# A change to a kernel

A Trainium2 kernel in raw Bass. Each change is traced through the code before it is run; then its result is given, and at the end why.

## The inputs

From the reference program:

~~~python
kernel_name = 'mk_sandwich_d1_jaxref_r8_84cd4a'
~~~

The reference program's inputs, by name, type and shape:

~~~text
L0_attn_x: float32 [8, 512, 128]
L0_attn_norm_g: float32 [128]
L0_attn_norm_b: float32 [128]
L0_attn_Wq: float32 [128, 1024]
L0_attn_Wkv: float32 [128, 2048]
L0_attn_q_scale: float32 [64]
L0_attn_k_scale: float32 [64]
L0_attn_null_kv: float32 [16, 4, 64]
L0_attn_Wout: float32 [1024, 128]
L0_ffn_weight: float32 [128, 128]
L0_ffn_bias: float32 [128]
~~~

## The kernel

This version passes the check below. Parts that the changes do not touch are left out, as marked.

~~~python
from contextlib import ExitStack
import concourse.bass as bass
from concourse import mybir
F32 = mybir.dt.float32
F32R = mybir.dt.float32r
ALU = mybir.AluOpType
ACT = mybir.ActivationFunctionType
AX = mybir.AxisListType
B, N, DIM = 8, 512, 128
H, DH, NNULL = 16, 64, 2
PAIRS = H // 2
TT = N // 128
KT = (N + NNULL + 127) // 128
KCOLS = KT * 128
GROUP = 16
PAD = 2 * KT + (KT - 1) * (128 // GROUP - 1)
MAX_ROW = PAD
SCALE = 8.0
KEYS = N + NNULL
BOUND = 64.0
DIST = 384 + N + NNULL
EPS = 1e-5
Q0 = [max(0, 128 * kt - NNULL) for kt in range(KT)]
QN = [N - q for q in Q0]
PCOL = [sum(QN[:kt]) for kt in range(KT)]
PW = sum(QN)
CHUNKS = [(0,), (1,), (2, 3, 4)]
NC = len(CHUNKS)
CW = [sum(QN[kt] for kt in c) for c in CHUNKS]
STEPS = range(PAIRS)
MIDDLE = {0: [("v0", 2)], 1: [("y", 0)], 2: [("v1", 0)], 3: [("v1", 2)], 4: [("v1", 4)], 5: [("xT", 1)], 6: [("xd", 0)],
          7: [("v0", 0)]}
LATE = {0: [("v0", 3)], 1: [("y", 1)], 2: [("v1", 1)], 3: [("v1", 3)], 4: [("xT", 0)], 6: [("f", 0)], 7: [("v0", 1)]}
END = {0: [("v0", 4)]}
def slot(table, u, first, last):
    uses = table.get(u, [])
    if first:
        uses = [("wd", 0) if k[0] == "xd" else k for k in uses if k[0] not in ("y", "f")]
    if last:
        uses = [k for k in uses if k[0] != "xT" and not (k[0] == "v0" and u == 7)]
    return uses
def group_of(u):
    return ("q", u + 2) if u % 2 == 0 else ("k", u + 3)
def step_of(what, v):
    return v - v % 2 - (2 if what == "q" else 3)
def bank_uses(first, last):
    a, b, c = [], [], []
    for u in STEPS:
# ... lines 49 to 59 left out
USES_PRO = [[("xT", 1), ("tok", 5), ("tok", 6), ("tok", 7)],
            [("null", 0), ("xT", 0)],
            [("kT", PAIRS), ("kT", PAIRS + 1), ("qT", PAIRS), ("v0", 0), ("v0", 1)]]
USES_TAIL = [[("xd", 0)], [("f", 0)], [("sum", PAIRS - 1)]]
TURN = 2
class Body:
    def __init__(self, b, first=False, last=False):
        self.b, self.first, self.last = b, first, last
        self.uses = bank_uses(first, last)
        if first:
            self.start, self.before = [len(u) for u in USES_PRO], USES_PRO
        else:
            self.start = [(b - 1) * len(loop) + (len(pro) + len(one)) for pro, one, loop in
                          zip(USES_PRO, bank_uses(True, False), bank_uses(False, False))]
            self.before = bank_uses(False, False)
        self.shift = PAIRS
    def _at(self, bank, key):
        if key in self.uses[bank]:
            return self.start[bank] + self.uses[bank].index(key)
        before = self.before[bank]
        return self.start[bank] - (len(before) - before.index((key[0], key[1] + self.shift)))
    def w(self, *key):
        bank = next(i for i, uses in enumerate(self.uses) if key in uses)
        return self._at(bank, key), bank
    def tok(self, u):
        return self._at(0, ("tok", u))
    def late(self, u):
        uses = [slot(LATE, s, self.first, self.last) + slot(END, s, self.first, self.last) for s in range(u)]
        return self.start[1] + sum(len(x) for x in uses)
    def n(self, *key):
        return self._at(TURN, key)
    def place(self, table, u):
        return slot(table, u, self.first, self.last)
    def ahead(self, v):
        return v < PAIRS or not self.last
    def behind(self, v):
        return v >= 0 or not self.first
    def pair(self, v):
        return self.b * PAIRS + v
class Prologue(Body):
    def __init__(self):
        self.b, self.first, self.last = -1, False, False
        self.uses, self.start = USES_PRO, [0] * 3
    def late(self, u):
        return len(USES_PRO[1])
class Tail(Body):
    def __init__(self):
        last = Body(B - 1, last=True)
        self.b, self.first, self.last = B - 1, False, True
        self.uses, self.before, self.shift = USES_TAIL, last.uses, 0
        self.start = [s + len(u) for s, u in zip(last.start, last.uses)]
def every_batch(eng, prologue, body, tail):
    prologue(Prologue())
    body(Body(0, first=True))
    with eng.Fori(1, B - 1) as b:
        body(Body(b))
    body(Body(B - 1, last=True))
    tail(Tail())
def wait_apart(eng, sem, value, carrier):
    eng.wait_ge(sem, value)
    if not isinstance(value, int):
        eng.sem_inc(carrier, 1)
DVE_STEPS_PRO, DVE_STEPS_FIRST, DVE_STEPS_LOOP = 20, 30, 58
def layer(nc, ins, out):
    (x, norm_g, norm_b, wq, wkv, q_scale, k_scale, null_kv, wout, weight, bias,
     c_ident, c_ones2, c_bias, c_krows, c_qrows, c_dist, c_slopes) = ins
    maxima = nc.dram_tensor("maxima", (B * PAIRS, 2, N), F32, kind="Internal").ap()
    with ExitStack() as ctx:
        def sb(name, shape, dt=F32):
            return ctx.enter_context(nc.sbuf_tensor(name, shape, dt))
        def split(name, shape):
            return [sb(f"{name}_{part}", shape, F32R) for part in ("hi", "lo")]
        def psum(name, shape):
            return ctx.enter_context(nc.psum_tensor(name, shape, F32))
        def sem(name):
            return ctx.enter_context(nc.semaphore(name))
# ... lines 136 to 139 left out
        w_q, w_k, w_v = (split(n, [128, H * DH]) for n in ("w_q", "w_k", "w_v"))
        wout_sb = sb("wout_sb", [128, PAIRS, DIM])
        wf_sb, wdT = sb("wf_sb", [128, 128]), sb("wdT", [128, 128])
# ... lines 143 to 151 left out
        var, lnv, rstd = sb("var", [128, TT]), sb("lnv", [128, TT]), sb("rstd", [128, TT])
        fstats, fmv = sb("fstats", [128, TT, 6]), sb("fmv", [128, TT, 2])
        fvar, flnv, frstd = sb("fvar", [128, TT]), sb("flnv", [128, TT]), sb("frstd", [128, TT])
        xln, xn = sb("xln", [128, TT, DIM]), sb("xn", [128, TT, DIM])
        xlnT = split("xlnT", [128, KCOLS])
# ... lines 157 to 161 left out
        v_sb = sb("v_sb", [128, KT, H * DH])
# ... lines 163 to 172 left out
        g_x, g_s, g_h, g_y = (sb(n, [128, N]) for n in ("g_x", "g_s", "g_h", "g_y"))
        scale_rows, large = sb("scale_rows", [1, 2 * DH]), sb("large", [1, 1])
        is_large = sb("is_large", [1, 1], mybir.dt.int32)
        def flat(t):
            return t[:].rearrange("p t d -> p (t d)")
        wd_sb, xd, xdT, xnT_f, out_sb = g_y[:, 0:128], g_y[:], flat(u_sb), flat(tmp), g_s
# ... lines 179 to 201 left out
        var_ready, rstd_ready, var_ln = sem("var_ready"), sem("rstd_ready"), sem("var_ln")
        fvar_ready, frstd_ready, fvar_ln = sem("fvar_ready"), sem("frstd_ready"), sem("fvar_ln")
        normed = sem("normed")
        xd_ready, out_ready = sem("xd_ready"), sem("out_ready")
        null_in, null_ln, null_r_ready = sem("null_in"), sem("null_ln"), sem("null_r_ready")
        wd_ready, null_ready = sem("wd_ready"), sem("null_ready")
# ... lines 208 to 222 left out
        S_LOADS = 8
        S_ROUNDS = B * PAIRS
        S_STEPS = 31
        def each_pair(eng, one):
            with eng.Fori(0, B) as b:
                with eng.Fori(0, PAIRS) as u:
                    one(b, u, b * PAIRS + u)
        def if_large(eng, search):
            eng.wait_ge(large_found, 1)
            flag = eng.value_load(is_large[0:1, 0:1])
            with eng.If(flag > 0):
                search()
            return flag
        N_CONST, N_LATE, N_ROWS = 8, 4, 6
        HALF = [slice(0, DH), slice(DH, 128)]
        BIAS = [slice(0, PAD + 1), slice(DH, DH + PAD + 1)]
# ... lines 239 to 243 left out
            def one(t, b):
                return t[bass.ds(b, 1)].rearrange("b p t d -> p (b t) d")
# ... lines 246 to 285 left out
            def store(b):
                sp.dma_start(one(out_t, b), out_sb[:].rearrange("p (t d) -> p t d", d=DIM)).then_inc(out_stored, 16)
            def load_x1(b):
                sp.dma_start(x1[:], one(x_t, b)).then_inc(x1_loaded, 16)
            def prologue(c):
                load_x1(0)
            def body(c):
                if not c.last:
                    sp.wait_ge(normed, c.b * 2 + 1)
                    sp.dma_start(x_in[:], one(x_t, c.b + 1)).then_inc(x_loaded, 16)
                if not c.first:
                    sp.wait_ge(out_ready, c.b)
                    store(c.b - 1)
                    load_x1(c.b)
            def tail(c):
                sp.wait_ge(out_ready, B)
                store(B - 1)
                sp.wait_ge(out_stored, 16 * B)
# ... lines 304 to 337 left out
            def add_first(c, u):
                if c.behind(u - 2):
                    pool.wait_ge(work_filled[TURN], c.n("sum", u - 2) + 1)
                for half in range(2):
                    p, a = probs[u % 2][half], added[u % 2][half]
                    pool.wait_ge(masked_early, c.pair(u) * 2 + half + 1)
                    pool.tensor_tensor(a[:], p[:, Q0[1]:N], p[:, PCOL[1]:PCOL[1] + QN[1]], ALU.add).then_inc(adding, 1)
            def add_rest(c, u):
                for half in range(2):
                    p, a = probs[u % 2][half], added[u % 2][half]
                    pool.wait_ge(masked, c.pair(u) * 2 + half + 1)
                    for kt in range(2, KT):
                        at = Q0[kt] - Q0[1]
                        pool.wait_ge(adding, c.pair(u) * 6 + half * 2 + kt)
                        pool.tensor_tensor(a[:, at:], a[:, at:], p[:, PCOL[kt]:PCOL[kt] + QN[kt]], ALU.add) \
                            .then_inc(adding if kt < KT - 1 else summed, 1)
            def search():
                pool.wait_ge(s_stored, S_ROUNDS * 32)
                pool.wait_ge(rows_in, 16 * N_ROWS)
            large_flag = if_large(pool, search)
            def set_rows(c, v):
                if not isinstance(c, Prologue):
                    wait_apart(pool, scored, (c.pair(v) - 1) * 2 * NC, pool_waited)
                with pool.If(large_flag > 0):
                    for half in range(2):
                        row = DH * half + MAX_ROW
                        pool.dma_start(q_rows[v % 2][row:row + 1, :], maxima[bass.ds(c.pair(v), 1), half]).then_inc(max_in, 16)
                    wait_apart(pool, max_in, c.pair(v) * 32 + 32, pool_waited)
                pool.sem_inc(rows_set, 1)
            def prologue(c):
                set_rows(c, PAIRS)
            def body(c):
                for u in STEPS:
                    if c.behind(u - 1):
                        mask(c, u - 1, 2)
                        add_rest(c, u - 1)
                    mask(c, u, 0)
                    if c.ahead(u + 1):
                        set_rows(c, u + 1)
                    mask(c, u, 1)
                    add_first(c, u)
            def tail(c):
                mask(c, PAIRS - 1, 2)
                add_rest(c, PAIRS - 1)
            every_batch(pool, prologue, body, tail)
        @block.scalar
        def _(act):
# ... lines 385 to 401 left out
            def exps(c, u, j):
                p0, v = PCOL[CHUNKS[j][0]], u % PAIRS
                for half in range(2):
                    k = (u * NC + j) * 2 + half
                    act.wait_ge(scored, c.b * (PAIRS * 2 * NC) + k + 1)
                    if j == 0 and half == 0 and c.behind(u - 2):
                        act.wait_ge(work_filled[TURN], c.n("sum", u - 2) + 1)
                    act.activation(probs[v % 2][half][:, p0:p0 + CW[j]], ps_scores[:, k % 4, 0:CW[j]], ACT.Exp,
                                   bias=key_bias[:, 2 * v + half:2 * v + half + 1]).then_inc(exped, 1)
            def squares(c, u):
                act.wait_ge(work_filled[0], c.tok(u) + 1)
                act.activation(sq[:], ps_work[:, 0:2, :], ACT.Square).then_inc(squared, 1)
            def roots(c, u):
                act.wait_ge(reduced, c.pair(u) + 4)
                act.activation(ln_ss[:], ss[:], ACT.Ln).then_inc(ss_ln, 1)
                act.wait_ge(ss_ln, c.pair(u) + 4)
                act.activation(r_tok[:], ln_ss[:], ACT.Exp, scale=-0.5).then_inc(rooted, 1)
            def root_sum(c, v):
                n = c.n("sum", v)
                act.wait_ge(work_filled[TURN], n + 1)
                act.activation(r_s[:], ps_work[:, TURN, :], ACT.Ln).then_inc(work_evacuated[TURN], 1)
                act.wait_ge(work_evacuated[TURN], n + 1)
                act.activation(r_s[:], r_s[:], ACT.Exp, scale=-1.0).then_inc(root_ready, 1)
            def high_q(c, v):
                act.wait_ge(work_filled[TURN], c.n("qT", v) + 1)
                if not isinstance(c, Prologue):
                    act.wait_ge(scored, (c.pair(v) - 1) * 2 * NC)
                act.activation(q_hi[v % 2][:], ps_work[:, TURN, :], ACT.Copy, scale=qk_scale[:, 0:1]).then_inc(q_high, 1)
            def high_k(c, v):
                act.wait_ge(work_filled[TURN], c.n("kT", v) + 1)
                act.activation(k_hi[:, v % PAIRS, NNULL:NNULL + N], ps_work[:, TURN, :], ACT.Copy).then_inc(k_high, 1)
            def rstd_of(ready, k, v, ln, ln_done, dst, done):
                act.wait_ge(ready, k + 1)
                act.activation(ln[:], v[:], ACT.Ln).then_inc(ln_done, 1)
                act.wait_ge(ln_done, k + 1)
                act.activation(dst[:], ln[:], ACT.Exp, scale=-0.5).then_inc(done, 1)
            def high_x(c, k):
                n, bank = c.w("xT", k)
                act.wait_ge(work_filled[bank], n + 1)
                if k == 0:
                    act.activation(xlnT[0][:, NNULL:NNULL + N], ps_work[:, bank, :], ACT.Copy).then_inc(x_high[0], 1)
                else:
                    act.activation(xnT_f, ps_work[:, bank, :], ACT.Identity, bias=b_sb[:, 0:1], scale=g_sb[:, 0:1]) \
                        .then_inc(work_evacuated[bank], 1)
                    act.wait_ge(work_evacuated[bank], n + 1)
                    act.activation(xnT[0][:], xnT_f, ACT.Copy).then_inc(x_high[1], 1)
            def evacuate_work(c, uses):
                for what, t in uses:
                    if what == "xT":
                        high_x(c, t)
                    if what in ("v0", "v1") and t > 0:
                        n, bank = c.w(what, t)
                        cols = slice(0, 512) if what == "v0" else slice(512, 1024)
                        act.wait_ge(work_filled[bank], n + 1)
                        act.activation(v_sb[:, t, cols], ps_work[:, bank, :], ACT.Copy).then_inc(work_evacuated[bank], 1)
            def split_weights(k, parts):
                act.wait_ge(weights_in[k], 16)
                act.activation(parts[0][:], w_in[:, k, :], ACT.Copy).then_inc(w_high, 1)
# ... lines 460 to 484 left out
                evacuate_work(c, [("v0", 1)])
            def body(c):
                for u in STEPS:
                    if c.behind(u - 1):
                        exps(c, u - 1, 2)
                    if c.ahead(u + 1):
                        high_q(c, u + 1)
                    if c.ahead(group_of(u)[1]):
                        squares(c, u)
                    exps(c, u, 0)
                    if c.ahead(group_of(u)[1]):
                        roots(c, u)
                    if c.ahead(u + 2):
                        high_k(c, u + 2)
                    exps(c, u, 1)
                    if c.behind(u - 1):
                        root_sum(c, u - 1)
                    evacuate_work(c, c.place(MIDDLE, u))
                    if u in (1, 2) and not c.last:
                        rstd_of(var_ready, (c.b + 1) * 2 + u - 1, var, lnv, var_ln, rstd, rstd_ready)
                    if u in (2, 3, 7) and not c.first:
                        rstd_of(fvar_ready, (c.b - 1) * 3 + (2, 3, 7).index(u), fvar, flnv, fvar_ln, frstd, frstd_ready)
                    if u == 4 and not c.last:
                        evacuate_work(c, c.place(LATE, u))
            def tail(c):
                exps(c, PAIRS - 1, 2)
                root_sum(c, PAIRS - 1)
                for k in range(3):
                    rstd_of(fvar_ready, (B - 1) * 3 + k, fvar, flnv, fvar_ln, frstd, frstd_ready)
            every_batch(act, prologue, body, tail)
        @block.tensor
        def _(pe):
            def search():
                def one_pair(b, u, i):
                    pe.wait_ge(s_turn, i + 1)
                    for k, src in enumerate((xln, xn)):
                        for t in range(TT):
                            mm = pe.transpose(ps_work[:, k, 128 * t:128 * t + 128], src[:, t, :], ident[:])
                    mm.then_inc(s_turned, 1)
                    pe.wait_ge(s_features, i + 1)
                    pe.matmul(ps_work[:, 0, :], s_wq, s_xnT, start=True, stop=True)
                    pe.matmul(ps_work[:, 1, :], s_wk, s_xT, start=True, stop=True).then_inc(s_projected, 1)
                    pe.wait_ge(s_squares, i + 1)
                    pe.matmul(ps_work[:, 2, :], ones2[:], s_qr, start=True, stop=True)
                    pe.matmul(ps_heads[:], ones2[:], s_kr[:, NNULL:NNULL + N], start=True, stop=True)
                    pe.matmul(ps_work[:, 0, 0:NNULL], ones2[:], s_kr[:, 0:NNULL], start=True, stop=True).then_inc(s_summed, 1)
                    pe.wait_ge(s_operands, i + 1)
                    for half in range(2):
                        for t in range(TT):
# ... lines 534 to 539 left out
                            pe.matmul(ps_scores[:, at + 1, 0:NNULL], q, s_k[HALF[half], N:N + NNULL],
                                      start=True, stop=True).then_inc(s_scored, 1)
                pe.wait_ge(consts_in, 16 * N_CONST)
                each_pair(pe, one_pair)
            if_large(pe, search)
            def use_work(c, *key):
                n, bank = c.w(*key)
                if not (isinstance(n, int) and n < 1):
                    pe.wait_ge(work_evacuated[bank], n)
                return ps_work[:, bank, :]
            def filled(c, *key):
                return work_filled[c.w(*key)[1]]
            def product(out_, a, b_):
                pe.matmul(out_, a[0], b_[0], start=True, stop=False)
                pe.matmul(out_, a[0], b_[1], start=False, stop=False)
                return pe.matmul(out_, a[1], b_[0], start=False, stop=True)
            def project(c, u):
# ... lines 557 to 559 left out
                if isinstance(c, Prologue) and u < 7:
                    pe.wait_ge(w_low, 1 if what == "k" else 2)
                use_work(c, "tok", u)
                pe.wait_ge(work_evacuated[1], c.late(u))
                for t in range(TT):
                    at = lead + 128 * t
                    o = ps_work[:, t // 2, 256 * (t % 2):256 * (t % 2) + 256]
                    mm = product(o, [x_[:, at:at + 128] for x_ in src], [w[:, cols] for w in weights])
                mm.then_inc(work_filled[0], 1)
            def turn(c, what, v):
                src, col = (qn if what == "qT" else kn), 128 * (v % 2)
                pe.wait_ge(work_evacuated[0], c.tok(step_of(what[0], v)) + 1)
                transposes(use_work(c, what, v), lambda t: src[:, t, col:col + 128], work_filled[TURN])
            def scores(c, u, j):
# ... lines 574 to 580 left out
                for kt in CHUNKS[j]:
# ... lines 582 to 586 left out
                    for n, (kk, qq, rows) in enumerate(parts):
                        for half in range(2):
                            o = ps_scores[0:end - 128 * kt, (k + half) % 4, at:at + QN[kt]]
                            mm = pe.matmul(o, kk[rows[half], :], qq[u % 2][rows[half], Q0[kt]:],
                                           start=(n == 0), stop=(n == len(parts) - 1))
                            if kt == CHUNKS[j][-1] and n == len(parts) - 1:
                                mm.then_inc(scored, 1)
                    at += QN[kt]
            def weigh(c, u):
                k = c.pair(u)
                pe.wait_ge(masked, 2 * k + 2)
                if c.behind(u - 1):
                    pe.wait_ge(headed, k)
                for kt in range(KT):
                    for half in range(2):
                        h0 = DH * (2 * (u % PAIRS) + half)
                        mm = pe.matmul(ps_heads[HALF[half], Q0[kt]:], v_sb[:, kt, h0:h0 + DH],
                                       probs[u % 2][half][:, PCOL[kt]:PCOL[kt] + QN[kt]],
                                       start=(kt == 0), stop=(kt == KT - 1))
                mm.then_inc(weighted, 1)
            def sums(c, u):
                o = use_work(c, "sum", u)
                pe.wait_ge(summed, c.pair(u) * 2 + 2)
                for half in range(2):
                    pe.matmul(o[HALF[half], 0:Q0[1]], ones[:], probs[u % 2][half][:, 0:Q0[1]], start=True, stop=True)
                for half in range(2):
                    mm = pe.matmul(o[HALF[half], Q0[1]:], ones[:], added[u % 2][half][:], start=True, stop=True)
                mm.then_inc(work_filled[TURN], 1)
            def value_tile(c, half, t):
                o = use_work(c, f"v{half}", t)
                product(o, [p[:, 128 * t:128 * t + 128] for p in xlnT],
                        [w[:, 512 * half:512 * half + 512] for w in w_v]).then_inc(filled(c, f"v{half}", t), 1)
            def transposes(o, src, done):
                for t in range(TT):
                    mm = pe.transpose(o[:, 128 * t:128 * t + 128], src(t), ident[:])
                mm.then_inc(done, 1)
            def turn_x(c, b, k):
                src = (xln, xn)[k]
                pe.wait_ge(normed, b * 2 + k + 1)
                transposes(use_work(c, "xT", k), lambda t: src[:, t, :], filled(c, "xT", k))
            def x_turned(c):
                pe.wait_ge(xn_split, c.b + 2)
            def add_out(o, t, pairs):
                for v in pairs:
                    mm = pe.matmul(o, heads[:, v, 128 * t:128 * t + 128], wout_sb[:, v, :],
                                   start=(v == 0), stop=(v == PAIRS - 1))
                return mm
            def project_out(c, k):
                pe.wait_ge(headed, c.pair(0))
                o = use_work(c, "y", k)
                for i in range(2):
                    mm = add_out(o[:, 128 * i:128 * i + 128], 2 * k + i, range(PAIRS))
                mm.then_inc(filled(c, "y", k), 1)
            def turn_xd(c, b):
                pe.wait_ge(xd_ready, b + 1)
                transposes(use_work(c, "xd", 0), lambda t: xd[:, 128 * t:128 * t + 128], filled(c, "xd", 0))
            def linear(c):
                o = use_work(c, "f", 0)
                pe.wait_ge(work_evacuated[0], c.w("xd", 0)[0] + 1)
                for t in range(TT):
                    mm = pe.matmul(o[:, 128 * t:128 * t + 128], xdT[:, 128 * t:128 * t + 128], wdT[:],
                                   start=True, stop=True)
                mm.then_inc(filled(c, "f", 0), 1)
            def prologue(c):
                pe.wait_ge(consts_in, 16 * N_CONST)
                o = use_work(c, "null", 0)
                pe.wait_ge(null_ready, 1)
                pe.matmul(o[:, 0:PAIRS * NNULL], ones2[:], null_sq[:].rearrange("p u n -> p (u n)"),
                          start=True, stop=True).then_inc(work_filled[1], 1)
                turn_x(c, 0, 0)
                turn_x(c, 0, 1)
# ... lines 658 to 664 left out
                pe.wait_ge(w_low, 3)
                value_tile(c, 0, 0)
                value_tile(c, 0, 1)
                pe.wait_ge(rows_in, 16 * N_ROWS)
                pe.wait_ge(wout_in, 16)
                pe.wait_ge(late_in, 16 * N_LATE)
            def fill(c, uses):
                for what, t in uses:
                    if what == "v0":
                        value_tile(c, 0, t)
                    if what == "v1":
                        value_tile(c, 1, t)
                    if what == "y":
                        project_out(c, t)
                    if what == "xd":
                        turn_xd(c, c.b - 1)
                    if what == "wd":
                        pe.wait_ge(wd_ready, 1)
                        pe.transpose(use_work(c, "wd", 0)[:, 0:128], wd_sb, ident[:]).then_inc(work_filled[0], 1)
                    if what == "f":
                        linear(c)
                    if what == "xT":
                        turn_x(c, c.b + 1, t)
            def body(c):
                for u in STEPS:
# ... lines 690 to 708 left out
            def tail(c):
                pe.wait_ge(exped, B * PAIRS * 2 * NC)
                pe.wait_ge(headed, c.pair(PAIRS - 2))
                for t in range(TT):
                    add_out(ps_scores[:, t, 0:DIM], t, range(PAIRS - 2))
                weigh(c, PAIRS - 1)
                sums(c, PAIRS - 1)
                pe.wait_ge(headed, c.pair(PAIRS - 1))
                for t in range(TT):
                    add_out(ps_scores[:, t, 0:DIM], t, [PAIRS - 2])
                pe.wait_ge(headed, c.pair(PAIRS))
                for t in range(TT):
                    mm = add_out(ps_scores[:, t, 0:DIM], t, [PAIRS - 1])
                mm.then_inc(y_summed, 1)
                turn_xd(c, B - 1)
                linear(c)
            every_batch(pe, prologue, body, tail)
        @block.vector
        def _(dve):
            own = Steps(dve, step, dve_waited)
            stepped, settle = own.stepped, own.settle
            def fetch(c, *key):
                n, bank = c.w(*key)
                dve.wait_ge(work_filled[bank], n + 1)
                return ps_work[:, bank, :]
            dve.wait_ge(scales_in, 32)
            dve.tensor_tensor(scale_rows[:, 0:DH], scale_rows[:, 0:DH], scale_rows[:, DH:2 * DH], ALU.mult).then_inc(found, 1)
            dve.wait_ge(found, 1)
            dve.tensor_reduce(large[:], scale_rows[:, 0:DH], AX.X, ALU.max, apply_absolute_value=True).then_inc(found, 1)
            dve.wait_ge(found, 2)
            dve.tensor_scalar(is_large[:], large[:], BOUND / SCALE, None, ALU.is_gt).then_inc(large_found, 1)
            def search():
                sown = Steps(dve, s_step, dve_waited)
                def sdo(ins_):
                    sown.stepped(ins_)
                    sown.settle(apart=True)
                def one_pair(b, u, i):
# ... lines 746 to 772 left out
                    sdo(dve.tensor_scalar(s_q, s_q, qk_scale[:, 0:1], None, ALU.mult))
                    dve.scalar_tensor_tensor(s_k, s_kr, 1e12, s_k, ALU.min, ALU.mult).then_inc(s_operands, 1)
                    dve.wait_ge(s_dist_in, 16)
                    for half in range(2):
# ... lines 777 to 795 left out
            if_large(dve, search)
            def evacuated(c, *key):
                return work_evacuated[c.w(*key)[1]]
            def layer_stats(src, st, agg, v, ready):
                for t in range(TT):
                    stepped(dve.bn_stats(st[:, t, :], src(t)))
                settle(apart=True)
                for t in range(TT):
                    stepped(dve.bn_aggr(agg[:, t, :], st[:, t, :]))
                settle()
                dve.tensor_scalar(v[:], agg[:, :, 1], EPS, None, ALU.add).then_inc(ready, 1)
            def standardise(dst, src, agg, r):
                for t in range(TT):
                    last = dve.tensor_scalar(dst[:, t, :], src[:, t, :], agg[:, t, 0:1], r[:, t:t + 1],
                                             ALU.subtract, ALU.mult)
                return last
            def prep_stats(b):
                dve.wait_ge(x_loaded, b * 16 + 16)
                layer_stats(lambda t: x_in[:, t, :], stats, mv, var, var_ready)
            def prep_xln(b):
                dve.wait_ge(rstd_ready, b * 2 + 1)
                standardise(xln, x_in, mv, rstd).then_inc(normed, 1)
                dve.wait_ge(normed, b * 2 + 1)
                layer_stats(lambda t: xln[:, t, :], stats, mv, var, var_ready)
            def prep_xn(b):
                dve.wait_ge(rstd_ready, b * 2 + 2)
                standardise(xn, xln, mv, rstd).then_inc(normed, 1)
            def evacuate_x(c, k):
                mid = slice(NNULL, NNULL + N)
                if k == 0:
                    src = fetch(c, "xT", 0)
                    dve.wait_ge(x_high[0], c.b + 2)
                    dve.tensor_tensor(xlnT[1][:, mid], src, xlnT[0][:, mid], ALU.subtract).then_inc(evacuated(c, "xT", k), 1)
                else:
                    dve.wait_ge(x_high[1], c.b + 2)
                    dve.tensor_tensor(xnT[1][:], xnT_f, xnT[0][:], ALU.subtract).then_inc(xn_split, 1)
            def evacuate_v(c, half, t):
                cols = slice(512 * half, 512 * half + 512)
                src = fetch(c, f"v{half}", t)
                if t == 0:
                    ins_ = dve.tensor_tensor(v_sb[:, 0, cols], src, null_v[:, cols], ALU.add)
                else:
                    ins_ = dve.tensor_copy(v_sb[:, t, cols], src)
                ins_.then_inc(evacuated(c, f"v{half}", t), 1)
            def reduce_squares(c, u):
                dve.wait_ge(squared, c.pair(u) + 4)
                dve.tensor_reduce(ss[:], sq[:].rearrange("p w (g d) -> p (w g) d", d=DH), AX.X, ALU.add).then_inc(reduced, 1)
            def normalise(c, u):
                what, v = group_of(u)
                fetch(c, "tok", u)
                dve.wait_ge(rooted, c.pair(u) + 4)
                if u == 7 or not isinstance(c, Prologue):
                    dve.wait_ge(work_filled[TURN], c.n(what + "T", v - 1) + 1)
                dst = qn if what == "q" else kn
                dve.scalar_tensor_tensor(dst[:].rearrange("p t (g d) -> p (t g) d", d=DH),
                                         r_tok[:].rearrange("p (g d) -> p g d", d=1).to_broadcast([128, 4 * TT, DH]), 1e12,
                                         ps_work[:, 0:2, :].rearrange("p w (g d) -> p (w g) d", d=DH), ALU.min, ALU.mult) \
                    .then_inc(work_evacuated[0], 1)
            def split_k(c, v):
                u = v % PAIRS
                mid = slice(NNULL, NNULL + N)
                src = fetch(c, "kT", v)
                dve.wait_ge(k_high, c.pair(v) + 1)
                dve.tensor_tensor(k_lo[:, u, mid], src, k_hi[:, u, mid], ALU.subtract).then_inc(work_evacuated[TURN], 1)
            def split_q(c, v):
                s = v % 2
                src = fetch(c, "qT", v)
                dve.wait_ge(q_high, c.pair(v) + 1)
                dve.scalar_tensor_tensor(q_lo[s][:], src, qk_scale[:, 0:1], q_hi[s][:],
                                         ALU.mult, ALU.subtract).then_inc(work_evacuated[TURN], 1)
            def finish_heads(c, u):
                dve.wait_ge(root_ready, c.pair(u) + 1)
                dve.wait_ge(weighted, c.pair(u) + 1)
                dve.tensor_tensor(heads[:, u % PAIRS, :], ps_heads[:, :], r_s[:], ALU.mult).then_inc(headed, 1)
            def quantise_scale(src, width):
                nb = width // 32
                stepped(dve.tensor_reduce(amax[:, 0:nb], blocks(src), AX.X, ALU.max, apply_absolute_value=True))
                settle()
                stepped(dve.tensor_scalar(scl[:, 0:nb], amax[:, 0:nb], 1 / 7.5, 1e-30, ALU.mult, ALU.max))
                settle()
                stepped(dve.reciprocal(rscl[:, 0:nb], scl[:, 0:nb]))
                settle()
                stepped(dve.tensor_tensor(blocks(g_x[:, 0:width]), blocks(src), spread(rscl[:, 0:nb], nb), ALU.mult))
                settle()
            def quantise_step(width):
                gx, gs, gh, gy = (g[:, 0:width] for g in (g_x, g_s, g_h, g_y))
                stepped(dve.tensor_tensor(gs, gx, gx, ALU.mult))
                settle()
                stepped(dve.tensor_scalar(gh, gs, 4.0, 1 / 16, ALU.is_ge, ALU.mult))
                stepped(dve.tensor_scalar(gy, gs, 16.0, 2 / 16, ALU.is_ge, ALU.mult))
                settle()
                stepped(dve.scalar_tensor_tensor(gh, gh, 1 / 16, gy, ALU.add, ALU.add))
                settle()
            def quantise_round(width):
                gx, gs, gh, gy = (g[:, 0:width] for g in (g_x, g_s, g_h, g_y))
                stepped(dve.scalar_tensor_tensor(gs, gh, 1.5 * 2 ** 24, gx, ALU.mult, ALU.add))
                settle()
                stepped(dve.scalar_tensor_tensor(gy, gh, -1.5 * 2 ** 24, gs, ALU.mult, ALU.add))
                settle()
                stepped(dve.tensor_tensor(gs, gy, gx, ALU.subtract))
                settle()
            def quantise_ties(width, done):
                nb = width // 32
                gx, gs, gh, gy = (g[:, 0:width] for g in (g_x, g_s, g_h, g_y))
                stepped(dve.tensor_tensor(gs, gs, gh, ALU.is_equal))
                settle()
                stepped(dve.tensor_tensor(gs, gs, gh, ALU.mult))
                settle()
                stepped(dve.scalar_tensor_tensor(gy, gs, -2.0, gy, ALU.mult, ALU.add))
                settle()
                dve.tensor_tensor(blocks(gy), blocks(gy), spread(scl[:, 0:nb], nb), ALU.mult).then_inc(done, 1)
            def blocks(a):
                return a.rearrange("p (a e) -> p a e", e=32)
            def spread(a, nb):
                return a.rearrange("p (a e) -> p a e", e=1).to_broadcast([128, nb, 32])
            def finish_y(c, k):
                src = fetch(c, "y", k)
                dve.tensor_copy(flat(y_sb)[:, 256 * k:256 * k + 256], src[:, 0:256]).then_inc(evacuated(c, "y", k), 1)
                if k == 1:
                    for i in range(2):
                        n, bank = c.w("y", i)
                        dve.wait_ge(work_evacuated[bank], n + 1)
                    layer_stats(lambda t: y_sb[:, t, :], fstats, fmv, fvar, fvar_ready)
            def finish_x1(b, y=y_sb):
                dve.wait_ge(frstd_ready, b * 3 + 1)
                stepped(standardise(tmp, y, fmv, frstd))
                dve.wait_ge(x1_loaded, b * 16 + 16)
                settle()
                stepped(dve.tensor_tensor(x1[:], tmp[:], x1[:], ALU.add))
                settle()
                layer_stats(lambda t: x1[:, t, :], fstats, fmv, fvar, fvar_ready)
            def start_xd(b):
                dve.wait_ge(frstd_ready, b * 3 + 2)
                stepped(standardise(u_sb, x1, fmv, frstd))
                settle()
                if not (isinstance(b, int) and b == 0):
                    dve.wait_ge(out_stored, 16 * b)
                quantise_scale(flat(u_sb), N)
            def finish_f(c):
                n, bank = c.w("f", 0)
                dve.tensor_tensor(y_sb[:], fetch(c, "f", 0).rearrange("p (t d) -> p t d", d=DIM),
                                  bias_sb[:].rearrange("p (a d) -> p a d", a=1).to_broadcast([128, TT, DIM]),
                                  ALU.add).then_inc(work_evacuated[bank], 1)
                dve.wait_ge(work_evacuated[bank], n + 1)
                layer_stats(lambda t: y_sb[:, t, :], fstats, fmv, fvar, fvar_ready)
            def finish_out(b):
                dve.wait_ge(frstd_ready, b * 3 + 3)
                stepped(standardise(tmp, y_sb, fmv, frstd))
                settle()
                dve.tensor_tensor(out_sb[:], flat(tmp), flat(x1), ALU.add).then_inc(out_ready, 1)
            def evacuate(c, uses, shared=False):
                for what, t in uses:
                    if what in ("v0", "v1") and (t == 0 or not shared):
                        evacuate_v(c, int(what[1]), t)
                    if what == "y":
                        finish_y(c, t)
                    if what == "xd":
                        dve.tensor_copy(xdT, fetch(c, "xd", 0)).then_inc(evacuated(c, "xd", 0), 1)
                    if what == "wd":
                        dve.tensor_copy(wdT[:], fetch(c, "wd", 0)[:, 0:128]).then_inc(evacuated(c, "wd", 0), 1)
                    if what == "f":
                        finish_f(c)
                    if what == "xT":
                        evacuate_x(c, t)
            def low_weights(k, parts):
                dve.wait_ge(w_high, k + 1)
                dve.tensor_tensor(parts[1][:], w_in[:, k, :], parts[0][:], ALU.subtract).then_inc(w_low, 1)
# ... lines 963 to 1000 left out
            def body(c):
                own.start(DVE_STEPS_PRO if c.first else (c.b - 1) * DVE_STEPS_LOOP + (DVE_STEPS_PRO + DVE_STEPS_FIRST))
                for u in STEPS:
                    if c.behind(u - 2):
                        finish_heads(c, u - 2)
                    if c.ahead(u + 1):
                        split_q(c, u + 1)
                    if c.ahead(group_of(u)[1]):
                        reduce_squares(c, u)
                        normalise(c, u)
                    if c.ahead(u + 2):
                        split_k(c, u + 2)
                    if not c.last:
                        if u == 1:
                            prep_stats(c.b + 1)
                        if u == 2:
                            prep_xln(c.b + 1)
                    if c.first:
                        if u == 4:
                            quantise_scale(wf_sb[:], 128)
                        if u == 5:
                            quantise_round(128)
                    if not c.first:
                        if u == 3:
                            finish_x1(c.b - 1)
                        if u == 4:
                            start_xd(c.b - 1)
                        if u == 5:
                            quantise_round(N)
                    evacuate(c, c.place(MIDDLE, u), True)
                    evacuate(c, c.place(LATE, u))
                    if not c.last and u == 2:
                        prep_xn(c.b + 1)
                    if u == 4:
                        quantise_step(128 if c.first else N)
                    if u == 5 and c.first:
                        quantise_ties(128, wd_ready)
                    elif u == 5:
                        quantise_ties(N, xd_ready)
                    evacuate(c, c.place(END, u))
                if not c.first:
                    finish_out(c.b - 1)
                if c.first:
                    own.check(DVE_STEPS_FIRST)
                elif not c.last:
                    own.check(DVE_STEPS_LOOP)
            def tail(c):
                finish_heads(c, PAIRS - 2)
                finish_heads(c, PAIRS - 1)
                dve.wait_ge(y_summed, 1)
                y = ps_scores[:, :, 0:DIM]
                layer_stats(lambda t: y[:, t, :], fstats, fmv, fvar, fvar_ready)
                finish_x1(B - 1, y)
                start_xd(B - 1)
                quantise_step(N)
                quantise_round(N)
                quantise_ties(N, xd_ready)
                evacuate(c, [("xd", 0)])
                finish_f(c)
                finish_out(B - 1)
            every_batch(dve, prologue, body, tail)
    return nc
class Steps:
    def __init__(self, eng, sem, carrier):
        self.carrier = carrier
        self.eng, self.sem, self.base, self.k = eng, sem, 0, 0
    def start(self, base):
        self.base, self.k = base, 0
    def stepped(self, ins):
        self.k += 1
        ins.then_inc(self.sem, 1)
    def settle(self, apart=False):
        if apart:
            wait_apart(self.eng, self.sem, self.base + self.k, self.carrier)
        else:
            self.eng.wait_ge(self.sem, self.base + self.k)
    def check(self, said):
        assert self.k == said, f"{self.k} steps, not {said}"
_INS = ["L0_attn_x", "L0_attn_norm_g", "L0_attn_norm_b", "L0_attn_Wq", "L0_attn_Wkv", "L0_attn_q_scale",
# ... lines 1080 to 1088 left out
    keys = np.arange(N + NNULL)
# ... lines 1090 to 1093 left out
    for kt in range(KT):
# ... lines 1095 to 1098 left out
    for kt in range(KT - 1):
# ... lines 1100 to 1114 left out
def kernel(**inputs):
# ... lines 1116 to 1122 left out
    for name, a in named:
        arrays[f"in_{name}_dram"] = a
        args.append(nc.dram_tensor(f"in_{name}_dram", a.shape, _mybir.dt.from_np(a.dtype), kind="ExternalInput").ap())
    out = nc.dram_tensor("out_dram", (B, N, DIM), F32, kind="ExternalOutput").ap()
# ... lines 1127 to 1130 left out
~~~

## The check

Each version is built for the chip and then run in the instruction-level simulator with its race detector on. The run must end, and the outputs must be finite and agree with the reference within bounds. A version can fail by a data race, a semaphore race, a deadlock, NaN or inf, wrong values, a read of memory that it has not written, or a refusal by the build. The simulator fills memory that was never written with NaN and refuses most reads of bytes that still belong to an earlier tile.

## Change 1, to the kernel above

~~~diff
--- before.py
+++ after.py
@@ -28,10 +28,10 @@
 NC = len(CHUNKS)
 CW = [sum(QN[kt] for kt in c) for c in CHUNKS]
 STEPS = range(PAIRS)
-MIDDLE = {0: [("v0", 2)], 1: [("y", 0)], 2: [("v1", 0)], 3: [("v1", 2)], 4: [("v1", 4)], 5: [("xT", 1)], 6: [("xd", 0)],
+MIDDLE = {0: [("v0", 2)], 1: [("y", 0)], 2: [("v1", 0)], 3: [("v1", 2)], 4: [("xT", 0)], 6: [("xd", 0)],
           7: [("v0", 0)]}
-LATE = {0: [("v0", 3)], 1: [("y", 1)], 2: [("v1", 1)], 3: [("v1", 3)], 4: [("xT", 0)], 6: [("f", 0)], 7: [("v0", 1)]}
-END = {0: [("v0", 4)]}
+LATE = {0: [("v0", 3)], 1: [("y", 1)], 2: [("v1", 1)], 3: [("v1", 3)], 4: [("xT", 1)], 6: [("f", 0)], 7: [("v0", 1)]}
+END = {0: [("v4", 0)]}
 def slot(table, u, first, last):
     uses = table.get(u, [])
     if first:
@@ -494,18 +494,17 @@
                     exps(c, u, 0)
                     if c.ahead(group_of(u)[1]):
                         roots(c, u)
+                    if u in (2, 3, 7) and not c.first:
+                        rstd_of(fvar_ready, (c.b - 1) * 3 + (2, 3, 7).index(u), fvar, flnv, fvar_ln, frstd, frstd_ready)
                     if c.ahead(u + 2):
                         high_k(c, u + 2)
                     exps(c, u, 1)
                     if c.behind(u - 1):
                         root_sum(c, u - 1)
                     evacuate_work(c, c.place(MIDDLE, u))
-                    if u in (1, 2) and not c.last:
-                        rstd_of(var_ready, (c.b + 1) * 2 + u - 1, var, lnv, var_ln, rstd, rstd_ready)
-                    if u in (2, 3, 7) and not c.first:
-                        rstd_of(fvar_ready, (c.b - 1) * 3 + (2, 3, 7).index(u), fvar, flnv, fvar_ln, frstd, frstd_ready)
-                    if u == 4 and not c.last:
-                        evacuate_work(c, c.place(LATE, u))
+                    evacuate_work(c, c.place(LATE, u))
+                    if u in (0, 1) and not c.last:
+                        rstd_of(var_ready, (c.b + 1) * 2 + u, var, lnv, var_ln, rstd, rstd_ready)
             def tail(c):
                 exps(c, PAIRS - 1, 2)
                 root_sum(c, PAIRS - 1)
@@ -600,6 +599,7 @@
                 for kt in range(KT):
                     for half in range(2):
                         h0 = DH * (2 * (u % PAIRS) + half)
+                        keys = min(128, KEYS - 128 * kt)
                         mm = pe.matmul(ps_heads[HALF[half], Q0[kt]:], v_sb[:, kt, h0:h0 + DH],
                                        probs[u % 2][half][:, PCOL[kt]:PCOL[kt] + QN[kt]],
                                        start=(kt == 0), stop=(kt == KT - 1))
@@ -616,6 +616,13 @@
                 o = use_work(c, f"v{half}", t)
                 product(o, [p[:, 128 * t:128 * t + 128] for p in xlnT],
                         [w[:, 512 * half:512 * half + 512] for w in w_v]).then_inc(filled(c, f"v{half}", t), 1)
+            def value_end(c):
+                o = use_work(c, "v4", 0)
+                for n, (x_, w) in enumerate(((xlnT[0], w_v[0]), (xlnT[0], w_v[1]), (xlnT[1], w_v[0]))):
+                    for half in range(2):
+                        mm = pe.matmul(o[HALF[half], :], x_[:, N:N + DH].bitcast(F32),
+                                       w[:, 512 * half:512 * half + 512].bitcast(F32), start=(n == 0), stop=(n == 2))
+                mm.then_inc(filled(c, "v4", 0), 1)
             def transposes(o, src, done):
                 for t in range(TT):
                     mm = pe.transpose(o[:, 128 * t:128 * t + 128], src(t), ident[:])
@@ -674,6 +681,8 @@
                         value_tile(c, 0, t)
                     if what == "v1":
                         value_tile(c, 1, t)
+                    if what == "v4":
+                        value_end(c)
                     if what == "y":
                         project_out(c, t)
                     if what == "xd":
@@ -837,6 +846,12 @@
                 else:
                     ins_ = dve.tensor_copy(v_sb[:, t, cols], src)
                 ins_.then_inc(evacuated(c, f"v{half}", t), 1)
+            def evacuate_end(c):
+                src = fetch(c, "v4", 0)
+                for half in range(2):
+                    ins_ = dve.tensor_copy(v_sb[0:KEYS - N, KT - 1, 512 * half:512 * half + 512],
+                                           src[DH * half:DH * half + KEYS - N, :])
+                ins_.then_inc(evacuated(c, "v4", 0), 1)
             def reduce_squares(c, u):
                 dve.wait_ge(squared, c.pair(u) + 4)
                 dve.tensor_reduce(ss[:], sq[:].rearrange("p w (g d) -> p (w g) d", d=DH), AX.X, ALU.add).then_inc(reduced, 1)
@@ -894,13 +909,15 @@
                 settle()
                 stepped(dve.tensor_tensor(gs, gy, gx, ALU.subtract))
                 settle()
-            def quantise_ties(width, done):
-                nb = width // 32
+            def quantise_ties(width):
                 gx, gs, gh, gy = (g[:, 0:width] for g in (g_x, g_s, g_h, g_y))
                 stepped(dve.tensor_tensor(gs, gs, gh, ALU.is_equal))
                 settle()
                 stepped(dve.tensor_tensor(gs, gs, gh, ALU.mult))
                 settle()
+            def quantise_end(width, done):
+                nb = width // 32
+                gs, gy = g_s[:, 0:width], g_y[:, 0:width]
                 stepped(dve.scalar_tensor_tensor(gy, gs, -2.0, gy, ALU.mult, ALU.add))
                 settle()
                 dve.tensor_tensor(blocks(gy), blocks(gy), spread(scl[:, 0:nb], nb), ALU.mult).then_inc(done, 1)
@@ -947,6 +964,8 @@
                 for what, t in uses:
                     if what in ("v0", "v1") and (t == 0 or not shared):
                         evacuate_v(c, int(what[1]), t)
+                    if what == "v4":
+                        evacuate_end(c)
                     if what == "y":
                         finish_y(c, t)
                     if what == "xd":
@@ -1011,33 +1030,30 @@
                     if c.ahead(u + 2):
                         split_k(c, u + 2)
                     if not c.last:
+                        if u == 0:
+                            prep_stats(c.b + 1)
                         if u == 1:
-                            prep_stats(c.b + 1)
+                            prep_xln(c.b + 1)
+                    if not c.first:
                         if u == 2:
-                            prep_xln(c.b + 1)
-                    if c.first:
-                        if u == 4:
-                            quantise_scale(wf_sb[:], 128)
-                        if u == 5:
-                            quantise_round(128)
-                    if not c.first:
+                            finish_x1(c.b - 1)
                         if u == 3:
-                            finish_x1(c.b - 1)
-                        if u == 4:
                             start_xd(c.b - 1)
-                        if u == 5:
-                            quantise_round(N)
+                    elif u == 3:
+                        quantise_scale(wf_sb[:], 128)
+                    width = 128 if c.first else N
+                    if u == 4:
+                        quantise_step(width)
+                    if u == 5:
+                        quantise_round(width)
+                        quantise_ties(width)
+                    if u == 6:
+                        quantise_end(width, wd_ready if c.first else xd_ready)
                     evacuate(c, c.place(MIDDLE, u), True)
-                    evacuate(c, c.place(LATE, u))
-                    if not c.last and u == 2:
+                    evacuate(c, c.place(LATE, u), True)
+                    evacuate(c, c.place(END, u))
+                    if not c.last and u == 1:
                         prep_xn(c.b + 1)
-                    if u == 4:
-                        quantise_step(128 if c.first else N)
-                    if u == 5 and c.first:
-                        quantise_ties(128, wd_ready)
-                    elif u == 5:
-                        quantise_ties(N, xd_ready)
-                    evacuate(c, c.place(END, u))
                 if not c.first:
                     finish_out(c.b - 1)
                 if c.first:
@@ -1054,7 +1070,8 @@
                 start_xd(B - 1)
                 quantise_step(N)
                 quantise_round(N)
-                quantise_ties(N, xd_ready)
+                quantise_ties(N)
+                quantise_end(N, xd_ready)
                 evacuate(c, [("xd", 0)])
                 finish_f(c)
                 finish_out(B - 1)
~~~

### Trace

1. Hunks in order.
   - MIDDLE/LATE/END: `("xT", 0)` moves to MIDDLE 4, `("xT", 1)` to LATE 4. `("v1", 4)` and `("v0", 4)` go. `("v4", 0)` enters END 0.
   - Scalar body: the `fvar` rstd moves up between `roots` and `high_k`. LATE is evacuated at every step. The `var` rstd moves to u = 0, 1.
   - `weigh`: a local `keys = min(128, KEYS - 128 * kt)`.
   - `value_end`: new PE matmuls into the work bank of `("v4", 0)`, halves on partitions 0-63 and 64-127, F32 bitcasts.
   - `fill`: calls it.
   - `evacuate_end`: writes `v_sb[0:KEYS - N, KT - 1, ...]`.
   - `quantise_ties` is split into `quantise_ties` and `quantise_end`.
   - `evacuate`: handles `v4`. The vector body runs preparation and normalisation a step earlier, and LATE is shared with Scalar.
   - Tail: calls both quantise parts.

2. Bank bookkeeping. `bank_uses` is partly left out. `late(u)` counts LATE plus END in bank 1. USES_TAIL puts `xd`, a MIDDLE item, in bank 0. So `xT 0` would sit in bank 0 and `xT 1` in bank 1. Keys are found by name through `w`, so their counts follow the tables. In the prologue USES_PRO keeps its own placement and `c.w` reads it.

3. Who evacuates LATE? Scalar takes `v0`/`v1` with t > 0: (v0,3), (v1,1), (v1,3), (v0,1). Vector, with `shared=True`, skips exactly t > 0. Each fill therefore has one evacuation increment. For `xT 1`, Scalar increments the bank semaphore and Vector increments `xn_split`; for `xT 0`, Scalar increments `x_high[0]` and Vector the bank. Single ownership holds.

4. Does `project(5)` still see the new `xlnT`? Formerly `late(5)` covered `xT 0`. Now `use_work(c, "tok", 5)` waits on bank 0, where MIDDLE 4 precedes tok 5. The evacuation of that use is Vector's write of `xlnT[1]`, itself behind `x_high[0]`. For `xnT`, `x_turned` waits `xn_split >= c.b + 2`; its call is in left-out lines.

5. Can Scalar overwrite `tmp` (`xnT_f`) while Vector still reads it in `finish_x1`? Vector reads `tmp` at u = 2, then settles on that step. Scalar's `roots(c, 4)` waits `reduced`, raised by Vector at u = 4, later than the settled read. The xT write at u = 4 follows it. Closed by `act.wait_ge(reduced, c.pair(u) + 4)`.

6. Does the earlier preparation cycle? At u = 0 Vector raises `var_ready` to 2(b+1)+1, and Scalar's end of step 0 waits exactly `(c.b + 1) * 2 + 0 + 1`. At u = 1 `prep_xln` consumes that rstd and raises the second count, Scalar answers at the end of step 1, and `prep_xn` waits for it at the end of Vector's step 1. `x_in` for b+1 is loaded after `normed >= 2b + 1`, which Vector passed in the preceding batch. SP's earlier store waits `out_ready`, given at the end of the preceding Vector body, before this wait. No cycle is visible in these lines.

7. The `fvar` chain: Scalar at u = 2 waits for 3(b-1)+1, raised by `finish_y` at Vector u = 1. At u = 3 it waits for +2, raised by `finish_x1` at u = 2. At u = 7 it waits for +3, raised by `finish_f` at u = 6. Each producer lies in an earlier step. Scalar holds `high_k` behind these waits, but Vector needs `high_k` in the same step only after the producer has run. Closed.

8. Vector step counts. First body: two preparation layers, 16, plus quantise 4 + 4 + 3 + 3 = 14, total 30. Loop: 16 + 8 (y) + 10 (x1) + 5 (xd) + 10 + 8 (f) + 1 (out) = 58. Both agree with the constants. `xd_ready` is now raised at u = 6 before the MIDDLE evacuation of `xd`, and `wd_ready` likewise in the first body.

9. `value_end` operands: stationary `x_[:, 512:576]`, 64 columns inside KCOLS = 640; moving 512 F32 columns; output one bank. Do the two interleaved groups clear each other? The Trainium skill's PSUM page limits the first matmul's clearing to the quadrants written; partitions 0-63 and 64-127 use different quadrants, so both groups accumulate correctly. `evacuate_end` copies partitions 0-1 and 64-65 to SBUF partitions 0-1.

10. Which bytes does that evacuation cover? KEYS = 514, N = 512, KT = 5, so `v_sb[0:2, 4, 0:1024]` is all that is written for tile 4. The removed `("v0", 4)` and `("v1", 4)` wrote `v_sb[:, t, cols]` on all 128 partitions. The remaining writers cover t = 0 to 3 only. Is partition 2-127 of tile 4 read?

11. `weigh` computes keys = 514 - 512 = 2 at kt = 4, yet its matmul is still `v_sb[:, kt, h0:h0 + DH]` against `probs[u % 2][half][:, PCOL[kt]:PCOL[kt] + QN[kt]]`. `keys` occurs nowhere in the call. Thus K = 128 and partitions 2-127 of `v_sb[:, 4, h0:h0+64]` are loaded. On batch 0, pair 0, half 0, h0 = 0, columns 0-63: no printed line has written them.

12. Would zero probabilities hide it? Masked probabilities in rows 2-127 could be 0, but 0 times NaN is NaN. The result would land in `ps_heads` queries 510-511 (Q0[4] = 510, QN = 2), then in `heads`. Could an initial fill exist? Part of the Vector prologue and the declarations are left out, and no printed line clears `v_sb`. The earlier full-height writes left no need for one, and the diff adds none.

13. Remaining place: END 0 now overwrites the pair 4-7 columns of tile 4 at u = 0, so it must follow the preceding batch's `weigh` of pair 7. The PE order is left out, so this stays open. It could arise at batch 1 at the earliest, after step 11's read.

14. Weighing: the certain fault on the printed lines is the full-height stationary read in the first `weigh`, which meets 126 unwritten partitions on every schedule, before any output exists. NaN in the heads would be its consequence. The forecast is a read of never-written memory; only an unseen clear of `v_sb` would save it.

Verdict before the run: it reads memory that it has not written, or goes out of bounds (chance of passing: 7 in 100).

### Result

The version read memory that it had not written, or went out of bounds.

~~~text
RuntimeError: Attempt to read data for sbuf tensor v_sb (id: 56) accessed memory that's partially uninitialized
~~~

## Trying a fix

Step 11 found this fault: `v_sb`, the tensor the message names, is partially uninitialized in tile 4, where `weigh` still reads 128 partitions. A repair can apply the unused `keys` (2 at kt = 4) to both operands, so that only written rows enter the contraction.

~~~diff
--- before.py
+++ after.py
@@ -601,6 +601,6 @@
                         h0 = DH * (2 * (u % PAIRS) + half)
                         keys = min(128, KEYS - 128 * kt)
-                        mm = pe.matmul(ps_heads[HALF[half], Q0[kt]:], v_sb[:, kt, h0:h0 + DH],
-                                       probs[u % 2][half][:, PCOL[kt]:PCOL[kt] + QN[kt]],
+                        mm = pe.matmul(ps_heads[HALF[half], Q0[kt]:], v_sb[0:keys, kt, h0:h0 + DH],
+                                       probs[u % 2][half][0:keys, PCOL[kt]:PCOL[kt] + QN[kt]],
                                        start=(kt == 0), stop=(kt == KT - 1))
                 mm.then_inc(weighted, 1)
~~~

Tiles 0 to 3 keep 128 rows; tile 4 contracts over the two rows that `evacuate_end` writes, and keys beyond 514 contribute nothing. Output rows, columns and accumulation flags stay the same. The remaining risk is order: END 0 replaces all 1024 columns of tile 4, so pair 7 of the preceding batch must be weighed first, and the PE order is left out. The tail's order suggests that `weigh` precedes END, so a pass is likely. Chance of passing: 83 in 100.

The patched version passed the check.

The pass confirms that two rows in both operands close the unwritten read, and that the u = 0 write of all 1024 columns raised no race or wrong value in the check; the patched version was not run on a chip. The order of `weigh` before END was a guess at left-out lines, and the printed tail has no END fill. The patch cures the fault, adds no wait and gives up no part of the change.

## Why change 1 failed

The deciding rule, that a read such as this plain matmul's must find every byte written, comes from the check's text. Before the change the evacuations of `("v0", 4)` and `("v1", 4)` wrote tile 4 at full height and protected the full-height load.

On a chip the rows would hold leftover bytes. Whether the probabilities against them are exact zeros depends on left-out lines, and leftover NaN or infinity would defeat even zeros. Harm is unclear and not run.

The trace in hindsight. The forecast before the first run was right. Steps 10 and 11 decided it. Recounts agree: 514 - 512 = 2, 128 - 2 = 126, and 30 and 58 Vector steps. Step 2 inferred banks from left-out `bank_uses`; step 4 left the place of `x_turned`'s call open; step 12 relied on no hidden clear of `v_sb`, which the message confirms for at least part of what was read. Step 13's doubt, columns of pairs 4-7 overwritten at u = 0, stays in the patched version, which keeps `("v4", 0)` at END 0. Its pass shows that no race was reported there; the lines that order it remain left out.

To carry over. When a change narrows the partitions written to a tile, check that each reader's partition slice is narrowed too or that another write covers the rest before the read, and that a newly computed bound such as `keys` actually appears in the operands.
